# A change to a kernel

A Trainium2 kernel in Tile for eight cores. Each change is traced through the code before it is run; then its result is given, and at the end why.

## The inputs

From the reference program:

~~~python
kernel_name = 'mk_adj_preln_d4_adj_r2_de08dc'
~~~

The reference program's inputs, by name, type and shape, before any split over the cores:

~~~text
x: bfloat16 [8, 1024, 256]
adj: bfloat16 [1024, 1024]
L0_gnn_weight: bfloat16 [256, 256]
L0_gnn_bias: bfloat16 [256]
L1_gnn_weight: bfloat16 [256, 256]
L1_gnn_bias: bfloat16 [256]
L2_gnn_w_qkv: bfloat16 [256, 768]
L2_gnn_w_proj: bfloat16 [256, 256]
L2_gnn_b_proj: bfloat16 [256]
L2_gnn_ln_gamma: bfloat16 [256]
L2_gnn_ln_beta: bfloat16 [256]
L3_gnn_Wq: bfloat16 [256, 256]
L3_gnn_bq: bfloat16 [256]
L3_gnn_Wk: bfloat16 [256, 256]
L3_gnn_bk: bfloat16 [256]
L3_gnn_Wv: bfloat16 [256, 256]
L3_gnn_bv: bfloat16 [256]
L3_gnn_Wo: bfloat16 [256, 256]
L3_gnn_bo: bfloat16 [256]
~~~

## The kernel

This version passes the check below. Lines that stand in the diff are not repeated here, as marked.

~~~python
from concourse import mybir
import concourse.bass as bass
from concourse.masks import make_identity
F32 = mybir.dt.float32
BF = mybir.dt.bfloat16
AF = mybir.ActivationFunctionType
ALU = mybir.AluOpType
AX = mybir.AxisListType
NT = 8
H2 = 512
SCALE = 32.0 ** -0.5
LAG = 3
def input_shard_spec():
    return {"x": (("core_a", "core_b", "hbm"), None, None)}
def kernel(tc, ins, outs):
    nc = tc.nc
    with (
        tc.sbuf_pool(name="c", bufs=1) as c,
        tc.sbuf_pool(name="w", bufs=2) as w,
        tc.sbuf_pool(name="pp", bufs=3) as pp,
        tc.psum_pool(name="ps", bufs=3) as ps,
        tc.psum_pool(name="po", bufs=1) as po,
    ):
        nc.scalar.preload_act_table_set("natural_log_exp_and_others")
        def const(shape, dt, name, tag=None, bufs=1):
            return c.tile(shape, dt, name=name, tag=tag or name, bufs=bufs)
        x_bf = const([128, NT, 256], BF, "x_bf")
        nc.sync.dma_start(out=x_bf[:], in_=ins["x"][0].rearrange("(p t) d -> p t d", t=NT))
        adj = const([128, NT, 1024], BF, "adj", "A")
        adj_src = ins["adj"][:, :].rearrange("(p t) m -> p t m", t=NT)
        for t in range(NT):
            (nc.scalar if t % 2 == 0 else nc.sync).dma_start(out=adj[:, t, :], in_=adj_src[:, t, :])
        ident = const([128, 128], BF, "ident")
        make_identity(nc, ident[:])
        ones = const([128, 128], BF, "ones")
        nc.gpsimd.memset(ones[:], 1.0)
        zeros = const([128, 512], BF, "zeros")
        nc.vector.memset(zeros[:], 0.0)
        eps = const([128, 1], F32, "eps")
        nc.gpsimd.memset(eps[:], 1e-5)
        mhalf = const([128, 4], F32, "mhalf")
        nc.gpsimd.memset(mhalf[:], -0.5)
        def load_w(name, ncols):
            t_ = const([128, 2, ncols], BF, "W" + name)
            nc.sync.dma_start(out=t_[:], in_=ins[name][:, :].rearrange("(k p) o -> p k o", p=128))
            return t_
        def load_bc(name):
# ... lines 48 to 57 stand in the diff
            f_ = const([128, 2], F32, "F" + name)
# ... lines 59 to 70 stand in the diff
        Wk = load_w("L3_gnn_Wk", 256)
        Wv = load_w("L3_gnn_Wv", 256)
# ... lines 73 to 80 stand in the diff
            n = len(srcs)
            st = w.tile([128, n, 6], F32, name="st" + tag)
            mv = w.tile([128, n, 2], F32, name="mv" + tag)
            for i in range(n):
                nc.vector.bn_stats(st[:, i, :], srcs[i])
            for i in range(n):
                nc.vector.bn_aggr(mv[:, i, :], st[:, i, :])
            rs = w.tile([128, n], F32, name="rs" + tag)
            nc.scalar.activation(rs[:], mv[:, :, 1], AF.Ln, bias=eps[:])
            nc.scalar.activation(rs[:], rs[:], AF.Exp, scale=-0.5)
            if rowscale is not None:
                nc.vector.tensor_tensor(rs[:], rs[:], rowscale, op=ALU.mult)
            nb = w.tile([128, n], F32, name="nb" + tag)
            nc.vector.scalar_tensor_tensor(nb[:], mv[:, :, 0], -1.0, rs[:], op0=ALU.mult, op1=ALU.mult)
            return rs, nb
        def ln_stats(srcs, tag):
            n = len(srcs)
            st = w.tile([128, n, 6], F32, name="st" + tag)
            mv = w.tile([128, n, 2], F32, name="mv" + tag)
            for i in range(n):
                nc.vector.bn_stats(st[:, i, :], srcs[i])
            for i in range(n):
                nc.vector.bn_aggr(mv[:, i, :], st[:, i, :])
            rs = w.tile([128, n], F32, name="rs" + tag)
            nc.gpsimd.tensor_scalar(rs[:], mv[:, :, 1], 1e-5, None, op0=ALU.add)
            nc.gpsimd.tensor_tensor(rs[:], rs[:], mhalf[:, 0:n], op=ALU.pow)
            return mv, rs
        def ln_bias(mv, rs, tag):
            nb = w.tile([128, mv.shape[1]], F32, name="nb" + tag)
            nc.vector.scalar_tensor_tensor(nb[:], mv[:, :, 0], -1.0, rs[:], op0=ALU.mult, op1=ALU.mult)
            return nb
        def ln_relu(src, dst, hf, rowscale=None, steady=False):
            ts = range(hf * 4, hf * 4 + 4)
            rs, nb = ln_coeffs([src[:, t, :] for t in ts], "h", None if rowscale is None else rowscale[:, hf * 4 : hf * 4 + 4])
            for i, t in enumerate(ts):
                sc, bi = rs[:, i : i + 1], nb[:, i : i + 1]
                if steady:
                    eng = nc.gpsimd if i % 2 else nc.vector
                    eng.tensor_scalar(dst[:, t, :], src[:, t, :], sc, bi, op0=ALU.mult, op1=ALU.add)
                elif i % 2 == 0:
                    nc.scalar.activation(dst[:, t, :], src[:, t, :], AF.Relu, scale=sc, bias=bi)
                else:
                    nc.vector.tensor_scalar(dst[:, t, :], src[:, t, :], sc, bi, op0=ALU.mult, op1=ALU.add)
                    nc.vector.tensor_scalar(dst[:, t, :], dst[:, t, :], 0.0, None, op0=ALU.max)
        evac_i = [0]
        def evac(dst, src, both=True):
            evac_i[0] += 1
            if both and evac_i[0] % 2:
                nc.scalar.activation(dst, src, AF.Copy)
# ... lines 130 to 136 stand in the diff
        ET = const([128, NT, 1024], BF, "ET")
        x1 = const([128, NT, 256], F32, "x1", "xx", 2)
        x1b = x1
        h1 = const([128, NT, 256], BF, "h1", "hh", 2)
        x2 = const([128, NT, 256], F32, "x2", "xx", 2)
        x2b = x2
        rdeg = const([128, NT], F32, "rdeg")
        dpos = const([128, NT], F32, "dpos")
        def transpose_adj(t0):
            tp = psum(BF)
            for a in range(2):
                blk = adj[:, t0 + a, :].rearrange("p (q s) -> p s q", s=NT)
                for s in range(NT):
                    nc.tensor.transpose(tp[:, a, s * 128 : (s + 1) * 128], blk[:, s, :], ident[:])
            return tp
        def adj_evac(t0, tp):
            for a in range(2):
                t = t0 + a
                dst, src = adjT[:, :, t * 128 : (t + 1) * 128], tp[:, a, :].rearrange("p (s q) -> p s q", s=NT)
                if a == 0:
                    nc.scalar.activation(dst, src, AF.Copy)
                else:
                    nc.vector.tensor_copy(dst, src)
        def degree(t):
            junk = w.tile([128, 1024], BF, name="junk", tag="df")
            nc.scalar.activation(junk[:], adj[:, t, :], AF.Copy, accum_out=deg[:, t : t + 1])
        def row_max():
            n = 512
            src = adj
            while n >= 64:
                nc.vector.tensor_tensor(ET[:, :, 0:n], src[:, :, 0:n], src[:, :, n : 2 * n], op=ALU.max)
                src = ET
                n //= 2
            nc.vector.reduce_max(amx[:].unsqueeze(2), ET[:, :, 0:64], axis=AX.X)
        def mask_rows(t):
            nc.vector.tensor_scalar(maskT[:, t, :], adjT[:, t, :], 0.0, None, op0=ALU.not_equal)
        def e_diff(t):
            nc.vector.tensor_scalar(adj[:, t, :], adj[:, t, :], amx[:, t : t + 1], None, op0=ALU.subtract)
        def e_rows(t):
            tp = po.tile([128, 1024], BF, name="O" if t % 2 else "Z")
            blk = adj[:, t, :].rearrange("p (q s) -> p s q", s=NT)
            for s in range(NT):
                nc.tensor.transpose(tp[:, s * 128 : (s + 1) * 128], blk[:, s, :], ident[:])
            nc.scalar.activation(ET[:, :, t * 128 : (t + 1) * 128], tp[:].rearrange("p (s q) -> p s q", s=NT), AF.Exp, scale=1e9)
        def y_mm(yp, h, nh, ms, ds=(0, 1)):
            for d in ds:
                for m in ms:
                    nc.tensor.matmul(
                        yp[:, d, :], lhsT=h[:, m, d * 128 : (d + 1) * 128], rhs=adjT[:, m, nh * H2 : (nh + 1) * H2],
                        start=(m == 0), stop=(m == NT - 1),
                    )
        def y_evac(yp, act=False):
            yT = w.tile([128, 2, 512], BF, name="yT")
            if act:
                nc.scalar.activation(yT[:, 0, :], yp[:, 0, :], AF.Copy)
            else:
# ... lines 193 to 213 stand in the diff
                nc.vector.scalar_tensor_tensor(
                    x2[:, t, :], zp[:, i // 2, (i % 2) * 256 : (i % 2 + 1) * 256], rdeg[:, t : t + 1], x1b[:, t, :], op0=ALU.mult, op1=ALU.add
                )
        def ln1(hf):
# ... lines 218 to 275 stand in the diff
            tps.append(transpose_adj(2))
            ln_relu(x_bf, h0, 1)
            adj_evac(2, tps[1])
            for t in (4, 6):
                adj_evac(t, transpose_adj(t))
            for t in range(5):
                degree(t)
            yp0, yp1 = psum(), psum()
            y_mm(yp0, h0, 0, range(8))
            row_max()
            yT0 = y_evac(yp0)
# ... lines 287 to 293 stand in the diff
            nc.scalar.activation(rdeg[:], rdeg[:], AF.Exp, scale=-0.5)
            nc.vector.tensor_tensor(rdeg[:], rdeg[:], dpos[:], op=ALU.mult)
            for t in range(0, 4):
                e_diff(t)
            fin0(0, zp0)
# ... lines 299 to 305 stand in the diff
                y_mm(yps[nh], h1, nh, range(4))
            fin0(1, zp1)
            ln1(1)
            y_mm(yps[0], h1, 0, range(4, 8))
            y_mm(yps[1], h1, 1, range(4, 8))
            for t in range(4, NT):
                e_diff(t)
            e_rows(1)
# ... lines 314 to 526 stand in the diff
~~~

## The check

Each version is built for the chip and then run in the instruction-level simulator with its race detector on. The run must end, and the outputs must be finite and agree with the reference within bounds. A version can fail by a data race, a semaphore race, a deadlock, NaN or inf, wrong values, a read of memory that it has not written, or a refusal by the build. The simulator fills memory that was never written with NaN and refuses most reads of bytes that still belong to an earlier tile. Tile gives a tile its slot at its first write; tiles of one tag take their slots in the order in which the code first writes them, while other ready work may be reordered; a deadlock over slots is found when the kernel is built.

## Change 1, to the kernel above

~~~diff
--- before.py
+++ after.py
@@ -48,10 +48,6 @@
             t_ = const([128, 256], BF, "B" + name)
             nc.sync.dma_start(out=t_[:], in_=ins[name][:].unsqueeze(0).broadcast_to([128, 256]))
             return t_
-        def load_row(name):
-            t_ = const([1, 256], BF, "R" + name)
-            nc.sync.dma_start(out=t_[:], in_=ins[name][:].unsqueeze(0))
-            return t_
         def load_col(name):
             t_ = const([128, 2], BF, "C" + name)
             nc.sync.dma_start(out=t_[:], in_=ins[name][:].rearrange("(k p) -> p k", p=128))
@@ -59,12 +55,12 @@
             nc.gpsimd.tensor_copy(f_[:], t_[:])
             return f_
         W0 = load_w("L0_gnn_weight", 256)
-        b0 = load_row("L0_gnn_bias")
+        b0 = load_bc("L0_gnn_bias")
         W1 = load_w("L1_gnn_weight", 256)
         b1 = load_bc("L1_gnn_bias")
         Wqkv = load_w("L2_gnn_w_qkv", 768)
         Wp = load_w("L2_gnn_w_proj", 256)
-        bp = load_row("L2_gnn_b_proj")
+        bp = load_bc("L2_gnn_b_proj")
         gam = load_bc("L2_gnn_ln_gamma")
         bet = load_bc("L2_gnn_ln_beta")
         Wq = load_w("L3_gnn_Wq", 256)
@@ -73,8 +69,8 @@
         Wo = load_w("L3_gnn_Wo", 256)
         bq = load_col("L3_gnn_bq")
         bk = load_col("L3_gnn_bk")
-        bv = load_row("L3_gnn_bv")
-        bo = load_row("L3_gnn_bo")
+        bv = load_bc("L3_gnn_bv")
+        bo = load_bc("L3_gnn_bo")
         def psum(dt=F32):
             return ps.tile([128, 2, 512 if dt == F32 else 1024], dt, name="S", tag="S")
         def ln_coeffs(srcs, tag, rowscale=None):
@@ -130,7 +126,7 @@
             else:
                 nc.vector.tensor_copy(dst, src)
         h0 = const([128, NT, 256], BF, "h0", "hh", 2)
-        adjT = const([128, NT, 1024], BF, "adjT")
+        adjT = const([128, NT, 1024], BF, "adjT", "AT")
         deg = const([128, NT], F32, "deg")
         maskT = const([128, NT, 1024], BF, "maskT", "M")
         amx = const([128, NT], F32, "amx")
@@ -193,21 +189,18 @@
                 nc.vector.tensor_copy(yT[:, 0, :], yp[:, 0, :])
             nc.scalar.activation(yT[:, 1, :], yp[:, 1, :], AF.Copy)
             return yT
-        def gconv_z(yT, W, nh, brow):
+        def gconv_z(yT, W, nh):
             zp = psum()
             for i in range(4):
                 o_ = zp[:, i // 2, (i % 2) * 256 : (i % 2 + 1) * 256]
                 for d in range(2):
-                    nc.tensor.matmul(o_, lhsT=yT[:, d, i * 128 : (i + 1) * 128], rhs=W[:, d, :], start=(d == 0), stop=(d == 1 and brow is None))
-                if brow is not None:
-                    nc.tensor.matmul(o_, lhsT=ones[0:1, :], rhs=brow[0:1, :], start=False, stop=True)
+                    nc.tensor.matmul(o_, lhsT=yT[:, d, i * 128 : (i + 1) * 128], rhs=W[:, d, :], start=(d == 0), stop=(d == 1))
             return zp
         def fin0(nh, zp):
             for a in range(2):
                 t = nh * 4 + a * 2
-                nc.vector.tensor_tensor(
-                    x1[:, t : t + 2, :].rearrange("p t d -> p (t d)"), zp[:, a, :], x_bf[:, t : t + 2, :].rearrange("p t d -> p (t d)"), op=ALU.add
-                )
+                dst = x1[:, t : t + 2, :].rearrange("p t d -> p (t d)")
+                nc.vector.tensor_tensor(dst, zp[:, a, :], dst, op=ALU.add)
         def fin1(nh, zp):
             for i in range(4):
                 t = nh * 4 + i
@@ -218,58 +211,44 @@
             ln_relu(x1, h1, hf, rowscale=rdeg)
             for t in range(hf * 4, hf * 4 + 4):
                 nc.gpsimd.tensor_tensor(x1b[:, t, :], x1[:, t, :], b1[:], op=ALU.add)
-        def qkv(hbuf, T, t0, nt, wq, wk, wv, cols, bvrow, relu, both):
-            hT, QT, KT, V = T
-            n = nt * 128
-            ns = slice(t0 * 128, t0 * 128 + n)
-            def do_t():
-                tp = psum(BF)
-                for d in range(2):
-                    for i in range(nt):
-                        nc.tensor.transpose(tp[:, d, i * 128 : (i + 1) * 128], hbuf[:, t0 + i, d * 128 : (d + 1) * 128], ident[:])
-                for d in range(2):
-                    if relu:
-                        nc.vector.tensor_scalar(hT[:, d, ns], tp[:, d, 0:n], 0.0, None, op0=ALU.max)
-                    else:
-                        evac(hT[:, d, ns], tp[:, d, 0:n], both)
-            def do_qk(dst, wt, bi):
+        def qkv2_first():
+            hT, QT, KT, V = T2
+            tp = psum(BF)
+            for d in range(2):
+                for i in range(4):
+                    nc.tensor.transpose(tp[:, d, i * 128 : (i + 1) * 128], h2[:, i, d * 128 : (d + 1) * 128], ident[:])
+            for d in range(2):
+                evac(hT[:, d, 0:H2], tp[:, d, 0:512])
+            for dst, c0 in ((KT, 256), (QT, 0)):
                 qp = psum()
                 for g in range(2):
                     for d in range(2):
-                        nc.tensor.matmul(qp[:, g, 0:n], lhsT=wt(d)[:, g * 128 : (g + 1) * 128], rhs=hT[:, d, ns], start=(d == 0), stop=(d == 1))
+                        nc.tensor.matmul(
+                            qp[:, g, :], lhsT=Wqkv[:, d, c0 + g * 128 : c0 + (g + 1) * 128], rhs=hT[:, d, 0:H2], start=(d == 0), stop=(d == 1)
+                        )
                 for g in range(2):
-                    if cols is None:
-                        evac(dst[:, g, ns], qp[:, g, 0:n], both)
-                    else:
-                        nc.vector.tensor_scalar(dst[:, g, ns], qp[:, g, 0:n], cols[bi][:, g : g + 1], None, op0=ALU.add)
-            def do_v():
-                vp = psum()
-                for i in range(nt):
-                    t = t0 + i
-                    o_ = vp[:, i // 2, (i % 2) * 256 : (i % 2 + 1) * 256]
-                    for d in range(2):
-                        nc.tensor.matmul(o_, lhsT=hT[:, d, t * 128 : (t + 1) * 128], rhs=wv(d), start=(d == 0), stop=(d == 1 and bvrow is None))
-                    if bvrow is not None:
-                        nc.tensor.matmul(o_, lhsT=ones[0:1, :], rhs=bvrow[0:1, :], start=False, stop=True)
-                for a in range(nt // 2):
-                    evac(V[:, t0 + a * 2 : t0 + a * 2 + 2, :].rearrange("p t d -> p (t d)"), vp[:, a, :], both)
-            return [do_t, lambda: do_qk(KT, wk, 1), lambda: do_qk(QT, wq, 0), do_v]
-        def qkv_tiles(tag):
-            return (
-                const([128, 2, 1024], BF, "hT" + tag, "hT", 1), const([128, 2, 1024], BF, "QT" + tag, "QT", 2),
-                const([128, 2, 1024], BF, "KT" + tag, "KT", 2), const([128, NT, 256], BF, "V" + tag, "V", 2),
-            )
+                    evac(dst[:, g, 0:H2], qp[:, g, :])
+            vp = psum()
+            for i in range(4):
+                for d in range(2):
+                    nc.tensor.matmul(
+                        vp[:, i // 2, (i % 2) * 256 : (i % 2 + 1) * 256], lhsT=hT[:, d, i * 128 : (i + 1) * 128], rhs=Wqkv[:, d, 512:768],
+                        start=(d == 0), stop=(d == 1),
+                    )
+            for a in range(2):
+                evac(V[:, a * 2 : a * 2 + 2, :].rearrange("p t d -> p (t d)"), vp[:, a, :])
         h2 = const([128, NT, 256], BF, "h2", "hh", 2)
-        T2 = qkv_tiles("2")
-        side = []
-        unit_i = [0]
-        def qkv2(hf):
-            return qkv(h2, T2, hf * 4, 4, lambda d: Wqkv[:, d, 0:256], lambda d: Wqkv[:, d, 256:512], lambda d: Wqkv[:, d, 512:768], None, None, hf == 1, hf == 0)
+        T2 = (
+            const([128, 2, 1024], BF, "hT2", "hT"), const([128, 2, 1024], BF, "QT2"),
+            const([128, 2, 1024], BF, "KT2"), const([128, NT, 256], BF, "V2"),
+        )
         ET_ = mybir.EngineType
         with tc.manual_schedule(engines={ET_.PE, ET_.DVE, ET_.Activation}):
             warm = psum()
             for i in range(8):
                 nc.tensor.matmul(warm[:, i % 2, :], lhsT=ones[:], rhs=zeros[:], start=True, stop=True)
+            for t in range(NT):
+                nc.gpsimd.tensor_tensor(x1[:, t, :], x_bf[:, t, :], b0[:], op=ALU.add)
             tps = [transpose_adj(0)]
             ln_relu(x_bf, h0, 0)
             adj_evac(0, tps[0])
@@ -287,7 +266,7 @@
             y_mm(yp1, h0, 1, range(8), (0,))
             for t in range(5, 8):
                 degree(t)
-            zp0 = gconv_z(yT0, W0, 0, b0)
+            zp0 = gconv_z(yT0, W0, 0)
             nc.vector.tensor_scalar(dpos[:], deg[:], 0.0, None, op0=ALU.is_gt)
             nc.vector.tensor_scalar(rdeg[:], deg[:], 1e-18, None, op0=ALU.max)
             nc.scalar.activation(rdeg[:], rdeg[:], AF.Ln)
@@ -299,7 +278,7 @@
             y_mm(yp1, h0, 1, range(8), (1,))
             yT1 = y_evac(yp1, True)
             ln1(0)
-            zp1 = gconv_z(yT1, W0, 1, b0)
+            zp1 = gconv_z(yT1, W0, 1)
             e_rows(0)
             yps = [psum(), psum()]
             for nh in range(2):
@@ -314,213 +293,387 @@
             for t in range(NT):
                 mask_rows(t)
             yT0 = y_evac(yps[0])
-            zp0 = gconv_z(yT0, W1, 0, None)
+            zp0 = gconv_z(yT0, W1, 0)
             yT1 = y_evac(yps[1], True)
             fin1(0, zp0)
-            zp1 = gconv_z(yT1, W1, 1, None)
+            zp1 = gconv_z(yT1, W1, 1)
             ln_relu(x2, h2, 0)
             fin1(1, zp1)
             for t in range(2, NT):
                 e_rows(t)
-            fs = qkv2(0)
-            fs[0]()
-            fs[1]()
-            fs[2]()
-            fs[3]()
+            qkv2_first()
             mv, rs = ln_stats([x2[:, t, :] for t in range(4, 8)], "t4")
             nb = ln_bias(mv, rs, "t4")
             for i in range(4):
                 t = 4 + i
                 nc.vector.tensor_scalar(h2[:, t, :], x2[:, t, :], rs[:, i : i + 1], nb[:, i : i + 1], op0=ALU.mult, op1=ALU.add)
-        for i, f in enumerate(qkv2(1)):
-            side.append((7 + 2 * i, f))
-        for t in range(NT):
-            nc.gpsimd.tensor_tensor(x2b[:, t, :], x2[:, t, :], bet[:], op=ALU.add)
+        PE, ACT, DVE, POOL = "PE", "ACT", "DVE", "POOL"
+        class Slots:
+            def __init__(self, tiles):
+                self.free = [(0.0, i, t_) for i, t_ in enumerate(tiles)]
+            def when(self):
+                return min(self.free)[0] if self.free else None
+            def take(self):
+                it = min(self.free)
+                self.free.remove(it)
+                return it
+        class Hold:
+            def __init__(self, slots, readers):
+                self.slots, self.readers, self.until, self.item = slots, readers, 0.0, None
+            @property
+            def tile(self):
+                return self.item[2]
+        class Task:
+            def __init__(self, engs, fn, deps=(), prio=0, takes=(), gives=(), rule=None):
+                self.__dict__.update(locals())
+                self.end = None
+                self.eng = None
+                tasks.append(self)
+        tasks = []
+        clock = {PE: 0.0, ACT: 0.0, DVE: 0.0, POOL: 0.0}
+        handles = {PE: nc.tensor, ACT: nc.scalar, DVE: nc.vector, POOL: nc.gpsimd}
+        def start_time(k, e):
+            t_ = clock[e]
+            for d in k.deps:
+                if d.end is None:
+                    return None
+                t_ = max(t_, d.end + (0.2 if d.eng != e else 0.0 if e == PE else 0.12))
+            for h in k.takes:
+                w_ = h.slots.when()
+                if w_ is None:
+                    return None
+                t_ = max(t_, w_ + 0.2)
+            if k.rule is not None and not k.rule(k, e, t_):
+                return None
+            return t_
+        def run_schedule():
+            while tasks:
+                best = None
+                opts = {}
+                for k in tasks:
+                    for e, dur in k.engs:
+                        st = start_time(k, e)
+                        if st is not None:
+                            opts.setdefault(e, []).append((st, k, dur))
+                            if best is None or st < best[0]:
+                                best = (st, e)
+                st, e = best
+                _, _, i = min((k.prio, s_, i) for i, (s_, k, d) in enumerate(opts[e]) if s_ <= st + 0.1)
+                st, k, dur = opts[e][i]
+                for h in k.takes:
+                    h.item = h.slots.take()
+                k.end = st + dur
+                k.eng = e
+                clock[e] = k.end
+                k.fn(handles[e])
+                for h in k.gives:
+                    h.readers -= 1
+                    h.until = max(h.until, k.end)
+                    if h.readers == 0:
+                        h.slots.free.append((h.until, h.item[1], h.item[2]))
+                tasks.remove(k)
         x3 = const([128, NT, 256], F32, "x3", "xx", 2)
         h3 = const([128, NT, 256], BF, "h3", "hh", 2)
-        T3 = qkv_tiles("3")
-        def proj(OT, Wt, brow, nt):
-            op_ = psum()
-            for i in range(nt):
-                o_ = op_[:, i // 2, (i % 2) * 256 : (i % 2 + 1) * 256]
+        T3all = const([128, 8, 1024], BF, "T3all", "AT")
+        T3 = (
+            const([128, 2, 1024], BF, "hT3", "hT"), T3all[:, 0:2, :], T3all[:, 2:4, :],
+            T3all[:, 4:6, :].rearrange("p a (t d) -> p (a t) d", d=256),
+        )
+        NPM = 24
+        PSUM_S = Slots([psum() for _ in range(3)])
+        PMS = Slots([pp.tile([128, 2, 512], BF, name="PM%d" % i, tag="PM%d" % i, bufs=1) for i in range(NPM)])
+        O, Z = po.tile([128, 512], F32, name="O"), po.tile([128, 512], F32, name="Z")
+        def projections(h_src, dep, T, t0, wk, wq, wv, cols, bvt, relu, K, Q, Vd):
+            hT, QT, KT, V = T
+            ns = slice(t0 * 128, t0 * 128 + 256)
+            s1, s2, s3 = Hold(PSUM_S, 1), Hold(PSUM_S, 2), Hold(PSUM_S, 1)
+            def tr(_):
+                tp = s1.tile[:].bitcast(BF)
+                for d in range(2):
+                    for i in range(2):
+                        nc.tensor.transpose(tp[:, 0, (d * 2 + i) * 128 : (d * 2 + i + 1) * 128], h_src[:, t0 + i, d * 128 : (d + 1) * 128], ident[:])
+            def tr_ev(_):
+                src = s1.tile[:].bitcast(BF)[:, 0, 0:512].rearrange("p (d n) -> p d n", d=2)
+                if relu:
+                    nc.vector.tensor_scalar(hT[:, :, ns], src, 0.0, None, op0=ALU.max)
+                else:
+                    nc.vector.tensor_copy(hT[:, :, ns], src)
+            def kq(_):
+                for a, wt in enumerate((wk, wq)):
+                    for g in range(2):
+                        for d in range(2):
+                            nc.tensor.matmul(
+                                s2.tile[:, a, g * 256 : (g + 1) * 256], lhsT=wt(d)[:, g * 128 : (g + 1) * 128], rhs=hT[:, d, ns],
+                                start=(d == 0), stop=(d == 1),
+                            )
+            def kq_ev(a, dst):
+                def f(_):
+                    src = s2.tile[:, a, :].rearrange("p (g n) -> p g n", g=2)
+                    if cols is None:
+                        nc.vector.tensor_copy(dst[:, :, ns], src)
+                    else:
+                        nc.vector.tensor_tensor(dst[:, :, ns], src, cols[a][:].unsqueeze(2).broadcast_to([128, 2, 256]), op=ALU.add)
+                return f
+            def v(_):
+                for i in range(2):
+                    for d in range(2):
+                        nc.tensor.matmul(
+                            s3.tile[:, 0, i * 256 : (i + 1) * 256], lhsT=hT[:, d, (t0 + i) * 128 : (t0 + i + 1) * 128], rhs=wv(d),
+                            start=(d == 0), stop=(d == 1),
+                        )
+            def v_ev(_):
+                src = s3.tile[:, 0, :].rearrange("p (t d) -> p t d", t=2)
+                if bvt is None:
+                    nc.vector.tensor_copy(V[:, t0 : t0 + 2, :], src)
+                else:
+                    nc.vector.tensor_tensor(V[:, t0 : t0 + 2, :], src, bvt[:].unsqueeze(1).broadcast_to([128, 2, 256]), op=ALU.add)
+            k = Task([(PE, 0.4)], tr, [dep], 1000, [s1])
+            k = kt_ = Task([(DVE, 0.35)], tr_ev, [k], 1, gives=[s1])
+            k = Task([(PE, 1.1)], kq, [k], 1000, [s2])
+            ke = Task([(DVE, 0.6)], kq_ev(0, KT), [k], 1, gives=[s2])
+            qe = Task([(DVE, 0.6)], kq_ev(1, QT), [k], 1, gives=[s2])
+            k = Task([(PE, 0.6)], v, [kt_], 1001, [s3])
+            ve = Task([(DVE, 0.6)], v_ev, [k], 1, gives=[s3])
+            for t in (t0, t0 + 1):
+                K[t], Q[t], Vd[t] = ke, qe, ve
+        class Done:
+            def __init__(self, end, eng):
+                self.end, self.eng = end, eng
+        x2b_done = {}
+        for t in range(NT):
+            x2b_done[t] = Task([(POOL, 0.63)], lambda _, t=t: nc.gpsimd.tensor_tensor(x2b[:, t, :], x2[:, t, :], bet[:], op=ALU.add), [], 5)
+        K2, Q2, V2d = {}, {}, {}
+        for t in range(4):
+            K2[t] = Q2[t] = V2d[t] = Done(0.0, DVE)
+        for t0 in (4, 6):
+            projections(
+                h2, Done(2.5, DVE), T2, t0, lambda d: Wqkv[:, d, 256:512], lambda d: Wqkv[:, d, 0:256], lambda d: Wqkv[:, d, 512:768],
+                None, None, False, K2, Q2, V2d,
+            )
+        K3, Q3, V3d = {}, {}, {}
+        class Pass:
+            pass
+        order = []
+        sent = []
+        def pv_pass():
+            for p in order:
+                if p.pv_left:
+                    return p
+            return None
+        def make_passes(T, K, Q, Vd, mask, t0, nt, groups, tail):
+            hT, QT, KT, V = T
+            nq = nt * 128
+            q0 = t0 * 128
+            OT = []
+            ps2 = []
+            for g in range(2):
+                p = Pass()
+                p.pv_left = NT
+                p.cnt = 0
+                p.out = 0
+                p.pvs = []
+                ps2.append(p)
+                order.append(p)
+            prev = {ps2[0]: order[-3] if len(order) > 2 else None, ps2[1]: ps2[0]}
+            def add_step(p, g, kts):
+                nk = len(kts)
+                pms = [Hold(PMS, 1), Hold(PMS, 1)]
+                masks = []
+                for hp in range(2):
+                    sh = Hold(PSUM_S, 1)
+                    pm = pms[hp]
+                    def smm(_, hp=hp, sh=sh):
+                        p.out += 1
+                        for jj in range(2):
+                            j = hp * 2 + jj
+                            sl = slice(32 * j, 32 * j + 32)
+                            for ki, kt in enumerate(kts):
+                                nc.tensor.matmul(
+                                    sh.tile[:, jj, ki * nq : (ki + 1) * nq], lhsT=KT[sl, g, kt * 128 : (kt + 1) * 128],
+                                    rhs=QT[sl, g, q0 : q0 + nq], start=True, stop=True,
+                                )
+                    def ex(_, sh=sh, pm=pm):
+                        nc.scalar.activation(pm.tile[:], sh.tile[:], AF.Exp, scale=SCALE)
+                    def mk(eng, pm=pm):
+                        m_ = mask[:, kts[0] : kts[-1] + 1, q0 : q0 + nq].unsqueeze(1).broadcast_to([128, 2, nk, nq])
+                        v_ = pm.tile[:].rearrange("p a (k q) -> p a k q", k=nk)
+                        eng.tensor_tensor(v_, v_, m_, op=ALU.mult)
+                    def may(k_, e, t_):
+                        cur = pv_pass()
+                        return cur is p or sum(q_.out for q_ in order if q_ is not cur) < NPM - 12
+                    n_s[0] += 1
+                    a = Task([(PE, 0.33)], smm, [K[t] for t in kts] + [Q[t0 + i] for i in range(nt)], n_s[0], [sh, pm], rule=may)
+                    b = Task([(ACT, 0.904)], ex, [a], n_s[0], gives=[sh])
+                    c_ = Task([(DVE, 0.61), (POOL, 2.08)], mk, [b], 3000 + n_s[0], rule=mask_rule)
+                    c_.is_mask = True
+                    masks.append(c_)
+                def pv(_):
+                    for ki, kt in enumerate(kts):
+                        for dst, is_o in ((O, True), (Z, False)):
+                            for j in range(4):
+                                hh = g * 4 + j
+                                sl = slice(32 * j, 32 * j + 32)
+                                nc.tensor.matmul(
+                                    dst[sl, 0:nq], lhsT=V[:, kt, hh * 32 : hh * 32 + 32] if is_o else ones[:, 0:32],
+                                    rhs=pms[j // 2].tile[:, j % 2, ki * nq : (ki + 1) * nq],
+                                    start=(p.cnt == 0), stop=(p.cnt == NT - 1),
+                                )
+                        p.cnt += 1
+                    p.out -= 2
+                    p.pv_left -= nk
+                def turn(k_, e, t_):
+                    return pv_pass() is p
+                deps = masks + [Vd[t] for t in kts]
+                if prev[p] is not None:
+                    deps.append(prev[p].norm)
+                p.pvs.append(Task([(PE, 0.62)], pv, deps, 2000 + n_s[0], gives=pms, rule=turn))
+            def add_norm(p, g):
+                nb_ = nq // 32
+                big = nq / 512.0
+                st = {}
+                def n0(_):
+                    st["zt"] = w.tile([128, 512], F32, name="zt", bufs=1)
+                    nc.vector.transpose(st["zt"][:, 0:nq], Z[:, 0:nq])
+                def n1(_):
+                    st["rzs"] = w.tile([128, 16], F32, name="rzs")
+                    nc.vector.reciprocal(st["rzs"][:, 0:nb_], st["zt"][:, 0:nq].rearrange("p (b r) -> p b r", r=32)[:, :, 0])
+                def n2(_):
+                    st["rz"] = w.tile([128, 512], F32, name="rz", bufs=1)
+                    nc.vector.transpose(st["rz"][:, 0:nq], st["rzs"][:, 0:nb_].unsqueeze(2).broadcast_to([128, nb_, 32]))
+                def n3(_):
+                    if not OT:
+                        OT.append(w.tile([128, 2, 512], BF, name="OT"))
+                    nc.vector.tensor_tensor(OT[0][:, g, 0:nq], O[:, 0:nq], st["rz"][:, 0:nq], op=ALU.mult)
+                k = Task([(DVE, 0.06 + 0.54 * big)], n0, list(p.pvs), 0)
+                k = Task([(DVE, 0.17)], n1, [k], 0)
+                k = Task([(DVE, 0.06 + 0.54 * big)], n2, [k], 0)
+                p.norm = Task([(DVE, 0.06 + 0.54 * big)], n3, [k], 0)
+            for g in range(2):
+                add_norm(ps2[g], g)
+            for gr in groups:
                 for g in range(2):
-                    nc.tensor.matmul(o_, lhsT=OT[:, g, i * 128 : (i + 1) * 128], rhs=Wt[:, g, :], start=(g == 0), stop=False)
-                nc.tensor.matmul(o_, lhsT=ones[0:1, :], rhs=brow[0:1, :], start=False, stop=True)
-            return [op_]
-        ready = set()
-        def later(*steps):
-            u = unit_i[0]
-            for du, f in steps:
-                u += du
-                side.append((u, f))
-        def tail2(t0, nt, OT):
+                    for kts in gr:
+                        add_step(ps2[g], g, kts)
+            for i in range(0, nt, 2):
+                tail(t0 + i, OT, i, [ps2[0].norm, ps2[1].norm])
+        n_s = [0]
+        def mask_rule(k, e, t_):
+            if e == DVE:
+                return True
+            if sent:
+                return False
+            older = [m for m in tasks if getattr(m, "is_mask", False) and m.deps[0].end is not None and m.deps[0].end <= t_ and m.prio < k.prio]
+            return len(older) >= 1
+        def ln_tasks(src, mid, deps, tag):
             k = {}
-            tag = "t%d" % nt
-            def p0():
-                ops = proj(OT, Wp, bp, nt)
-                o = w.tile([128, 4, 256], BF, name="to", bufs=1)[:, 0:nt, :]
-                for a in range(nt // 2):
-                    nc.vector.tensor_copy(o[:, 2 * a : 2 * a + 2, :].rearrange("p t d -> p (t d)"), ops[0][:, a, :])
-                k["mv"], k["rs"] = ln_stats([o[:, i, :] for i in range(nt)], tag)
-                s1 = w.tile([128, 4, 256], F32, name="ts", bufs=1)[:, 0:nt, :]
-                for i in range(nt):
-                    nc.gpsimd.tensor_tensor(s1[:, i, :], o[:, i, :], x2b[:, t0 + i, :], op=ALU.add)
-                k["o"], k["s1"] = o, s1
-            def p1():
-                o, s1, rs = k["o"], k["s1"], k["rs"]
-                nb = ln_bias(k["mv"], rs, tag)
-                for i in range(nt):
-                    nc.vector.tensor_scalar(o[:, i, :], o[:, i, :], rs[:, i : i + 1], nb[:, i : i + 1], op0=ALU.mult, op1=ALU.add)
-                nc.vector.tensor_tensor(o, o, gam[:].unsqueeze(1).broadcast_to([128, nt, 256]), op=ALU.mult)
-                nc.vector.tensor_tensor(x3[:, t0 : t0 + nt, :], s1, o, op=ALU.add)
-                k["mv"], k["rs"] = ln_stats([x3[:, t0 + i, :] for i in range(nt)], tag)
-            def p2():
-                rs = k["rs"]
-                nb = ln_bias(k["mv"], rs, tag)
-                for i in range(nt):
-                    eng = nc.gpsimd if i % 2 else nc.vector
-                    eng.tensor_scalar(h3[:, t0 + i, :], x3[:, t0 + i, :], rs[:, i : i + 1], nb[:, i : i + 1], op0=ALU.mult, op1=ALU.add)
-            fs = qkv(h3, T3, t0, nt, lambda d: Wq[:, d, :], lambda d: Wk[:, d, :], lambda d: Wv[:, d, :], (bq, bk), bv, True, False)
-            later((2, p0), (nt // 2 + 2, p1), (nt // 2 + 2, p2), (2, fs[0]), (1, fs[1]), (1, fs[2]), (1, lambda: (fs[3](), ready.update(range(t0, t0 + nt)))))
-        everyB = []
-        def tail3(t0, nt, OT):
-            later((3, lambda: tail3_a(t0, nt, OT)))
-        def tail3_a(t0, nt, OT):
-            ops = proj(OT, Wo, bo, nt)
-            mine = w.tile([128, nt, 256], BF, name="mine%d" % nt)
-            for a in range(nt // 2):
-                nc.vector.tensor_tensor(mine[:, 2 * a : 2 * a + 2, :].rearrange("p t d -> p (t d)"), ops[0][:, a, :],
-                    x3[:, t0 + 2 * a : t0 + 2 * a + 2, :].rearrange("p t d -> p (t d)"), op=ALU.add)
-            if t0 == 0:
-                every = const([128, 8, nt * 256], BF, "everyA", "A")
-            else:
-                if t0 == 4:
-                    everyB.append(const([128, 2, 8, 512], BF, "everyB", "M"))
-                every = everyB[0][:, t0 // 2 - 2]
-            with tc.collective(replica_groups=[list(range(8))], shared_outs=[every[:]], sems=1) as cc:
-                (recv,) = cc.sems
-                cc.remote_dma_broadcast_einops(
-                    every[:], mine[:].rearrange("p a b -> p (a b)"), remote_sem=recv, repeat="R p f -> S p R f"
+            def stats(_):
+                st = w.tile([128, 2, 6], F32, name="st" + tag)
+                k["mv"] = w.tile([128, 2, 2], F32, name="mv" + tag)
+                for i in range(2):
+                    nc.vector.bn_stats(st[:, i, :], src(i))
+                for i in range(2):
+                    nc.vector.bn_aggr(k["mv"][:, i, :], st[:, i, :])
+            def rstd(_):
+                k["rs"] = w.tile([128, 2], F32, name="rs" + tag)
+                nc.gpsimd.tensor_scalar(k["rs"][:], k["mv"][:, :, 1], 1e-5, None, op0=ALU.add)
+                nc.gpsimd.tensor_tensor(k["rs"][:], k["rs"][:], mhalf[:, 0:2], op=ALU.pow)
+            def bias(_):
+                k["nb"] = w.tile([128, 2], F32, name="nb" + tag)
+                nc.vector.scalar_tensor_tensor(k["nb"][:], k["mv"][:, :, 0], -1.0, k["rs"][:], op0=ALU.mult, op1=ALU.mult)
+            a = Task([(DVE, 0.95)], stats, deps, 2)
+            b = Task([(POOL, 0.95)], rstd, [a], 0)
+            return Task([(DVE, 0.08)], bias, [b], 2), k
+        def proj(slot, OT, i, Wt):
+            for a in range(2):
+                for g in range(2):
+                    nc.tensor.matmul(
+                        slot.tile[:, 0, a * 256 : (a + 1) * 256], lhsT=OT[0][:, g, (i + a) * 128 : (i + a + 1) * 128], rhs=Wt[:, g, :],
+                        start=(g == 0), stop=(g == 1),
+                    )
+        def tail2(t0, OT, i, deps):
+            sl = Hold(PSUM_S, 1)
+            r = {}
+            def ev(_):
+                r["o"] = w.tile([128, 2, 256], BF, name="to")
+                nc.vector.tensor_tensor(
+                    r["o"][:], sl.tile[:, 0, :].rearrange("p (t d) -> p t d", t=2), bp[:].unsqueeze(1).broadcast_to([128, 2, 256]), op=ALU.add
                 )
-                cc.wait_inc(recv, 16, acquire=[every[:]])
-            dst = outs[0][:, :, :].rearrange("r (p t) d -> p r t d", t=NT)
-            for r in range(8):
-                (nc.sync if r % 2 else nc.scalar).dma_start(
-                    out=dst[:, r, t0 : t0 + nt, :].rearrange("p t d -> p (t d)"), in_=every[:, r, :],
+            def s1(_):
+                r["s"] = w.tile([128, 2, 256], F32, name="ts")
+                nc.gpsimd.tensor_tensor(r["s"][:], r["o"][:], x2b[:, t0 : t0 + 2, :], op=ALU.add)
+            def norm(_):
+                for a in range(2):
+                    nc.vector.tensor_scalar(
+                        r["u"][:, a, :], r["o"][:, a, :], k1["rs"][:, a : a + 1], k1["nb"][:, a : a + 1], op0=ALU.mult, op1=ALU.add
+                    )
+            def norm_(_):
+                r["u"] = w.tile([128, 2, 256], BF, name="tu")
+                norm(_)
+            def gamma(_):
+                nc.vector.tensor_tensor(r["u"][:], r["u"][:], gam[:].unsqueeze(1).broadcast_to([128, 2, 256]), op=ALU.mult)
+            def addx(_):
+                nc.vector.tensor_tensor(x3[:, t0 : t0 + 2, :], r["s"][:], r["u"][:], op=ALU.add)
+            def h3n(_):
+                for a in range(2):
+                    nc.vector.tensor_scalar(
+                        h3[:, t0 + a, :], x3[:, t0 + a, :], k2["rs"][:, a : a + 1], k2["nb"][:, a : a + 1], op0=ALU.mult, op1=ALU.add
+                    )
+            def addbo(_):
+                nc.gpsimd.tensor_tensor(x3[:, t0 : t0 + 2, :], x3[:, t0 : t0 + 2, :], bo[:].unsqueeze(1).broadcast_to([128, 2, 256]), op=ALU.add)
+            a = Task([(PE, 0.55)], lambda _: proj(sl, OT, i, Wp), deps, 1000, [sl])
+            e = Task([(DVE, 0.6)], ev, [a], 1, gives=[sl])
+            t1, k1 = ln_tasks(lambda j: r["o"][:, j, :], None, [e], "a")
+            ts = Task([(POOL, 1.2)], s1, [e, x2b_done[t0], x2b_done[t0 + 1]], 1)
+            a = Task([(DVE, 0.52)], norm_, [t1], 2)
+            a = Task([(DVE, 0.36)], gamma, [a], 2)
+            a = Task([(DVE, 0.6)], addx, [a, ts], 2)
+            t2, k2 = ln_tasks(lambda j: x3[:, t0 + j, :], None, [a], "b")
+            hk = Task([(DVE, 0.65)], h3n, [t2], 2)
+            bo_done[t0] = Task([(POOL, 1.2)], addbo, [hk], 5)
+            projections(h3, hk, T3, t0, lambda d: Wk[:, d, :], lambda d: Wq[:, d, :], lambda d: Wv[:, d, :], (bk, bq), bv, True, K3, Q3, V3d)
+        bo_done = {}
+        mines = {}
+        every_b = []
+        def tail3(t0, OT, i, deps):
+            sl = Hold(PSUM_S, 1)
+            c0, nt = (0, 4) if t0 < 4 else (t0, 2)
+            def ev(_):
+                if c0 not in mines:
+                    mines[c0] = w.tile([128, nt, 256], BF, name="mine%d" % nt)
+                nc.vector.tensor_tensor(
+                    mines[c0][:, t0 - c0 : t0 - c0 + 2, :], sl.tile[:, 0, :].rearrange("p (t d) -> p t d", t=2), x3[:, t0 : t0 + 2, :], op=ALU.add
                 )
-        class Pass:
-            def __init__(self, T, mask, tail, t0, nt, g, shared):
-                self.__dict__.update(locals())
-                self.cnt = 0
-                self.O = None
-        backlog = []
-        def emit_exp(ps_, kts, hp):
-            hT, QT, KT, V = ps_.T
-            q0, nq = ps_.t0 * 128, ps_.nt * 128
-            g = ps_.g
-            S = psum()
-            for jj in range(2):
-                j = hp * 2 + jj
-                sl = slice(32 * j, 32 * j + 32)
-                for ki, kt in enumerate(kts):
-                    nc.tensor.matmul(
-                        S[:, jj, ki * nq : (ki + 1) * nq], lhsT=KT[sl, g, kt * 128 : (kt + 1) * 128], rhs=QT[sl, g, q0 : q0 + nq],
-                        start=True, stop=True,
+            def send(_):
+                sent.append(t0)
+                mine = mines[c0]
+                if c0 == 0:
+                    every = const([128, 8, nt * 256], BF, "everyA", "A")
+                else:
+                    if c0 == 4:
+                        every_b.append(const([128, 2, 8, 512], BF, "everyB", "M"))
+                    every = every_b[0][:, c0 // 2 - 2]
+                with tc.collective(replica_groups=[list(range(8))], shared_outs=[every[:]], sems=1) as cc:
+                    (recv,) = cc.sems
+                    cc.remote_dma_broadcast_einops(
+                        every[:], mine[:].rearrange("p a b -> p (a b)"), remote_sem=recv, repeat="R p f -> S p R f"
                     )
-            PM = pp.tile([128, 2, 512], BF, name="PM", bufs=20)
-            nc.scalar.activation(PM[:], S[:], AF.Exp, scale=SCALE)
-            eng = nc.gpsimd if unit_i[0] % 4 == 2 else nc.vector
-            nk = len(kts)
-            mk = ps_.mask[:, kts[0] : kts[-1] + 1, q0 : q0 + nq].unsqueeze(1).broadcast_to([128, 2, nk, nq])
-            pm = PM[:].rearrange("p a (k q) -> p a k q", k=nk)
-            eng.tensor_tensor(pm, pm, mk, op=ALU.mult)
-            return PM
-        def emit_pv(ps_, kts, PMs):
-            hT, QT, KT, V = ps_.T
-            nq = ps_.nt * 128
-            if ps_.O is None:
-                ps_.O = po.tile([128, 512], F32, name="O")
-                ps_.Z = po.tile([128, 512], F32, name="Z")
-            for ki, kt in enumerate(kts):
-                for dst, is_o in ((ps_.O, True), (ps_.Z, False)):
-                    for j in range(4):
-                        hh = ps_.g * 4 + j
-                        sl = slice(32 * j, 32 * j + 32)
-                        nc.tensor.matmul(
-                            dst[sl, 0:nq], lhsT=V[:, kt, hh * 32 : hh * 32 + 32] if is_o else ones[:, 0:32],
-                            rhs=PMs[j // 2][:, j % 2, ki * nq : (ki + 1) * nq],
-                            start=(ps_.cnt == 0), stop=(ps_.cnt == NT - 1),
-                        )
-                ps_.cnt += 1
-            if ps_.cnt == NT:
-                nb_ = nq // 32
-                zt = w.tile([128, 512], F32, name="zt", bufs=1)
-                rzs = w.tile([128, 16], F32, name="rzs")
-                rz = w.tile([128, 512], F32, name="rz", bufs=1)
-                nc.vector.transpose(zt[:, 0:nq], ps_.Z[:, 0:nq])
-                nc.vector.reciprocal(rzs[:, 0:nb_], zt[:, 0:nq].rearrange("p (b r) -> p b r", r=32)[:, :, 0])
-                nc.vector.transpose(rz[:, 0:nq], rzs[:, 0:nb_].unsqueeze(2).broadcast_to([128, nb_, 32]))
-                OT = ps_.shared
-                nc.vector.tensor_tensor(OT[:, ps_.g, 0:nq], ps_.O[:, 0:nq], rz[:, 0:nq], op=ALU.mult)
-                if ps_.g == 1:
-                    ps_.tail(ps_.t0, ps_.nt, OT)
-        def mk_pair(T, mask, tail, t0, nt):
-            OT = w.tile([128, 2, 512], BF, name="OT")
-            return [Pass(T, mask, tail, t0, nt, g, OT) for g in range(2)]
-        units = []
-        def add(ps_, kt_groups):
-            for kts in kt_groups:
-                units.append((ps_, kts))
+                    cc.wait_inc(recv, 16, acquire=[every[:]])
+                dst = outs[0][:, :, :].rearrange("r (p t) d -> p r t d", t=NT)
+                for r_ in range(8):
+                    (nc.scalar if c0 == 6 and r_ % 2 else nc.sync).dma_start(
+                        out=dst[:, r_, c0 : c0 + nt, :].rearrange("p t d -> p (t d)"), in_=every[:, r_, :],
+                    )
+            a = Task([(PE, 0.55)], lambda _: proj(sl, OT, i, Wo), deps, 1000, [sl])
+            e = Task([(DVE, 0.6)], ev, [a, bo_done[t0]], 1, gives=[sl])
+            if t0 + 2 == c0 + nt:
+                Task([(POOL, 1.0)], send, [e], 4)
         full = [[k] for k in range(8)]
         pairs = [[k, k + 1] for k in range(0, 8, 2)]
-        a0, a1 = mk_pair(T2, maskT, tail2, 0, 4)
-        add(a0, full[:4]); add(a1, full[:4]); add(a0, full[4:]); add(a1, full[4:])
+        make_passes(T2, K2, Q2, V2d, maskT, 0, 4, [full[:4], full[4:]], tail2)
         for t0 in (4, 6):
-            a0, a1 = mk_pair(T2, maskT, tail2, t0, 2)
-            add(a0, pairs); add(a1, pairs)
-        a0, a1 = mk_pair(T3, ET, tail3, 0, 4)
-        for ks in (full[:4], full[4:6], full[6:]):
-            add(a0, ks); add(a1, ks)
+            make_passes(T2, K2, Q2, V2d, maskT, t0, 2, [pairs], tail2)
+        make_passes(T3, K3, Q3, V3d, ET, 0, 4, [full[:4], full[4:6], full[6:]], tail3)
         for t0 in (4, 6):
-            a0, a1 = mk_pair(T3, ET, tail3, t0, 2)
-            add(a0, pairs); add(a1, pairs)
-        active = [None]
-        step_i = [0]
-        hold = [0]
-        def drain(limit, most):
-            for _ in range(most):
-                sel = None
-                for i, (ps_, kts, PMs, st) in enumerate(backlog):
-                    if active[0] is ps_ or (active[0] is None and step_i[0] >= hold[0]):
-                        sel = i
-                        break
-                if sel is None or backlog[sel][3] > step_i[0] - limit:
-                    return False
-                ps_, kts, PMs, st = backlog.pop(sel)
-                active[0] = ps_
-                emit_pv(ps_, kts, PMs)
-                if ps_.cnt == NT:
-                    active[0] = None
-                    hold[0] = step_i[0] + 2
-            return True
-        def run_side(upto):
-            while side and min(s_[0] for s_ in side) <= upto:
-                i = min(range(len(side)), key=lambda k: side[k][0])
-                side.pop(i)[1]()
+            make_passes(T3, K3, Q3, V3d, ET, t0, 2, [pairs], tail3)
         with tc.manual_schedule(engines={ET_.PE, ET_.DVE, ET_.Activation, ET_.Pool}):
-            for ps_, kts in units:
-                PMs = []
-                for hp in range(2):
-                    run_side(unit_i[0])
-                    while ps_.T is T3 and not ready.issuperset(kts):
-                        run_side(min(s_[0] for s_ in side))
-                    PMs.append(emit_exp(ps_, kts, hp))
-                    unit_i[0] += 1
-                backlog.append((ps_, kts, PMs, step_i[0]))
-                drain(3, 2)
-                step_i[0] += 1
-            while backlog:
-                hold[0] = 0
-                step_i[0] += 8
-                drain(0, 1)
-            run_side(1 << 30)
+            run_schedule()
~~~

### Trace

1. Hunks in order.
   - `load_row` is removed. `b0`, `bp`, `bv`, `bo` become `load_bc` tiles [128,256] BF.
   - `adjT` gets tag "AT".
   - `gconv_z` loses its bias row. `fin0` becomes in place on `x1`.
   - `qkv` becomes `qkv2_first` (tiles 0 to 3) and `projections` (two tiles at a time). QT2, KT2 and V2 get one buffer each.
   - `x1` is pre-filled on Pool with x + b0.
   - `Slots`, `Hold`, `Task` and `run_schedule` replace the unit loop and emit instructions in a simulated order.
   - `T3all` takes tag "AT"; 24 PM tiles have a tag each; three "S" tiles and one `O` and one `Z` are held for the whole second block.
   - `make_passes`, `ln_tasks`, `tail2` and `tail3` replace the old passes and tails.

2. `x1`. The Pool loop writes `x1[:, t, :] = x_bf + b0`, and `fin0` then does `dst = zp + dst`. The old path added b0 through `ones[0:1, :]` in PSUM. The value is the same, with one PSUM input per VectorE instruction. Tile orders the Pool write before the VectorE read through the tile itself. Closed.

3. Space. PM was 20 × 2 KiB = 40 KiB and is now 24 × 2 KiB = 48 KiB. QT, KT and V drop from two buffers of 4 KiB to one, giving back 12 KiB. "tu" adds 2 × 1 KiB. "to" goes from 1 × 2 KiB to 2 × 1 KiB, and "ts" from 1 × 4 KiB to 2 × 2 KiB. A row tile already cost 512 bytes on all partitions. The net is about −2 KiB, so no growth. PSUM: three tiles of two banks, plus `O` and `Z` of one bank each, are 8 banks, which the Trainium skill gives as the whole of PSUM.

4. Shared tags. `T3all` [128,8,1024] BF is 16 KiB, the size of `adjT`, whose printed reads (`y_mm`, `mask_rows`) stand in the first block. `T3all[:, 4:6, :]` split with d=256 gives [128,8,256], as V needs. "hT3" takes the slot of "hT2", whose last reads are the `kq` and `v` tasks of the h2 projections. On the intended order those come before tail 2. Closed, provided that order holds.

5. Weight order in `projections(h_src, dep, T, t0, wk, wq, wv, cols, ...)`. For T2, `Wqkv[:, d, 256:512]` is wk and 0:256 is wq, as before. For T3, `(bk, bq)` is indexed by a in (wk, wq): a=0 is bk on KT. Correct.

6. Is ReLU kept on h2? The old `qkv2(hf)` passed `hf == 1` as `relu`, so tiles 4 to 7 were clamped at the transpose's evacuation. Those tiles are written in the first block by `nc.vector.tensor_scalar(h2[:, t, :], ..., op0=ALU.mult, op1=ALU.add)`, with no max. The new call for `t0 in (4, 6)` ends `None, None, False, K2, Q2, V2d`, so `relu` is False and `tr_ev` takes `nc.vector.tensor_copy(hT[:, :, ns], src)`. No other printed line clamps them. `qkv2_first` copies tiles 0 to 3, which `ln_relu(x2, h2, 0)` has clamped. So half of the keys, queries and values of layer 2 come from unclamped inputs: finite but wrong.

7. The scheduler's dependencies. `start_time` uses `k.deps`, `k.takes` and `k.rule` only. For the first pair, `make_passes` sets `p.pvs = []` for both passes and then runs, in this order:
   - `for g in range(2): add_norm(ps2[g], g)`
   - `for gr in groups:` … `add_step(ps2[g], g, kts)`
   
   Only `add_step` appends: `p.pvs.append(Task([(PE, 0.62)], pv, ...))`.

8. What does the norm chain wait for? `add_norm` builds `Task([(DVE, 0.06 + 0.54 * big)], n0, list(p.pvs), 0)`. At that call `p.pvs` is empty, and `list(...)` copies it, so `n0.deps` is `[]` for good. Appending later to `p.pvs` does not reach the copy, and `self.__dict__.update(locals())` stores the copy. `n0` has no `rule` and no `takes`. Could another condition hold it back? `turn` and `may` are attached only to `pv` and `smm`; none to `n0`.

9. First trips of `run_schedule`. All clocks are 0.0. The eight `x2b` tasks offer Pool at 0.0. `n0` of all twelve passes (six pairs of two) offers DVE at `clock[DVE] = 0.0` with prio 0. Since `best` changes only on a strictly smaller start, Pool is taken first and its clock goes to 0.63. Next, DVE at 0.0 is best: `smm` on tiles 0 to 3 starts no earlier than 0.2, because `Done(0.0, DVE)` adds 0.2 on another engine. The minimum on DVE is `n0` of the first pass, nq = 512. It emits `nc.vector.transpose(st["zt"][:, 0:nq], Z[:, 0:nq])`.

10. Who has written `Z` by then? The tile `Z` is made by `po.tile([128, 512], F32, name="Z")` just before. Its only writer is `nc.tensor.matmul(dst[sl, 0:nq], ...)` inside `pv`. A `pv` task needs its masks, which need `ex`, which needs `smm`. None of these has been emitted at DVE time 0.0. So the read of `Z` comes first in emission order, and Tile by itself makes no semaphore here toward a write not yet traced. The bank last held `e_rows` data of the earlier "Z" tile. The read therefore meets a tile with no content of its own.

11. A middle trip and the last. At 0.6 the next prio-0 DVE tasks are the other `n0` and the `n1` of the first pass; `n3` then reads `O`, equally unwritten. Every pass's norm is emitted this way, ahead of its own `pv`. The gate `deps.append(prev[p].norm)` is satisfied at once, and `tail2`'s `proj` follows on an `OT` made from nothing. This also breaks the order that step 4 relied on.

12. Remaining places. In `tail3` the send depends only on the second `ev` of a chunk. On the intended timing the first has the earlier start, or the lower index on a tie, at equal prio. The new `cols[a][:].unsqueeze(2).broadcast_to(...)` operand is SBUF beside one PSUM input, which is legal. "everyA" (16 KiB) fits the slot of `adj`.

13. Weighing. Two faults stand: the lost ReLU on h2 tiles 4 to 7, and the norm chain with an empty dependency list. The second comes first and is certain, since the emission order is computed by fixed numbers in the code. The first instruction of the second block on VectorE reads `Z` before any `pv` writes it. The forecast is a refused read of memory that was never written or still belongs to the earlier tile. The lost ReLU would show only if the run got further. Some risk remains that the builder stops the unwritten tile under another name.

Verdict before the run: it reads memory that it has not written, or goes out of bounds (chance of passing: 2 in 100).

### Result

The version deadlocked.

~~~text
concourse.bass_interp.DeadlockException: Deadlock detected!
Tile zt_746 (needed by I-747, InstStreamTranspose from kernel.py::536) is waiting for a slot of tag 'zt' (without tag= or offset=, a tile's tag is its name) of pool 'w' (bufs=1); all of that tag's slots are held by zt_740.
If the tiles on a line above must be live at the same time, raise bufs= for their tag or give some of them another tag.
Core 0, ins I-753, InstReciprocal from kernel.py::539 deadlocked waiting for instruction I-747, InstStreamTranspose from kernel.py::536 to start in instruction I-753
Core 0, ins I-756, InstReciprocal from kernel.py::539 deadlocked waiting for instruction I-747, InstStreamTranspose from kernel.py::536 to complete in instruction I-756
Core 0, ins I-756, InstReciprocal from kernel.py::539 deadlocked waiting for instruction I-753, InstReciprocal from kernel.py::539 to start in instruction I-756
Core 0, ins I-758, InstStreamTranspose from kernel.py::542 deadlocked waiting for instruction I-753, InstReciprocal from kernel.py::539 to complete in instruction I-758
Core 0, ins I-758, InstStreamTranspose from kernel.py::542 deadlocked waiting for instruction I-756, InstReciprocal from kernel.py::539 to start in instruction I-758
Core 0, ins I-764, InstStreamTranspose from kernel.py::542 deadlocked waiting for instruction I-758, InstStreamTranspose from kernel.py::542 to start in instruction I-764
Core 0, ins I-770, InstTensorTensor from kernel.py::546 deadlocked waiting for instruction I-758, InstStreamTranspose from kernel.py::542 to complete in instruction I-770
Core 0, ins I-770, InstTensorTensor from kernel.py::546 deadlocked waiting for instruction I-764, InstStreamTranspose from kernel.py::542 to start in instruction I-770
Core 0, ins I-772, InstTensorTensor from kernels/tile_own_81cf7
~~~

## Trying a fix

Step 8 found it: with `n0.deps` empty, `zt_746` of I-747 wants the one 'zt' slot that `zt_740` holds, and I-753 queues ahead of its release. The norm must see the later-filled `p.pvs`. Step 6's lost ReLU is mended too. The message is cut.

~~~diff
--- before.py
+++ after.py
@@ -449,5 +449,5 @@
             projections(
                 h2, Done(2.5, DVE), T2, t0, lambda d: Wqkv[:, d, 256:512], lambda d: Wqkv[:, d, 0:256], lambda d: Wqkv[:, d, 512:768],
-                None, None, False, K2, Q2, V2d,
+                None, None, True, K2, Q2, V2d,
             )
         K3, Q3, V3d = {}, {}, {}
@@ -545,5 +545,5 @@
                         OT.append(w.tile([128, 2, 512], BF, name="OT"))
                     nc.vector.tensor_tensor(OT[0][:, g, 0:nq], O[:, 0:nq], st["rz"][:, 0:nq], op=ALU.mult)
-                k = Task([(DVE, 0.06 + 0.54 * big)], n0, list(p.pvs), 0)
+                k = Task([(DVE, 0.06 + 0.54 * big)], n0, p.pvs, 0)
                 k = Task([(DVE, 0.17)], n1, [k], 0)
                 k = Task([(DVE, 0.06 + 0.54 * big)], n2, [k], 0)
~~~

`start_time` now walks the shared list, full when `run_schedule` runs, so each `n0` follows its pass's `pv` tasks, and the next pass waits for `norm`. One 'zt' slot then suffices, and `Z` and `O` are written before they are read. `True` restores the clamp on h2 tiles 4 to 7. No space is added. The risk is the new emission order: a two-buffer tail tag taken a third time too early, or a stalled schedule. Neither looks likely. Chance of passing: 88 in 100.

The patched version deadlocked.

~~~text
concourse.bass_interp.DeadlockException: Deadlock detected!
Tile to_1482 (needed by I-1483, InstTensorTensor from kernel.py::598) is waiting for a slot of tag 'to' (without tag= or offset=, a tile's tag is its name) of pool 'w' (bufs=2); all of that tag's slots are held by to_1468, to_1478.
If the tiles on a line above must be live at the same time, raise bufs= for their tag or give some of them another tag.
Core 0, ins I-1504, InstBNStats from kernel.py::573 deadlocked waiting for instruction I-1483, InstTensorTensor from kernel.py::598 to start in instruction I-1504
Core 0, ins I-1505, InstBNStats from kernel.py::573 deadlocked waiting for instruction I-1504, InstBNStats from kernel.py::573 to start in instruction I-1505
Core 0, ins I-1506, InstBNStatsAggregate from kernel.py::575 deadlocked waiting for instruction I-1504, InstBNStats from kernel.py::573 to complete in instruction I-1506
[cut]
~~~

### A second try, on top of the first

The first fault is gone: 'zt' is no longer named, and one that it hid shows. `to_1482` of I-1483 wants a third slot of the two-buffer tag 'to' while `to_1468` and `to_1478` are held. `tail2` runs four times. Its `proj` has priority 1000, while `smm` has the smaller `n_s[0]` and takes each freed PSUM slot, so projections likely pile up until the scores run out. Then three `ev` are emitted before `norm_` of the first tail, a later VectorE instruction and the last reader there. `run_schedule` counts PSUM and PM slots, not these tags. A repair can bound the live tails: the projection two tails later waits for `h3n`, which covers 'ts', 'tu' and the statistics too, without space. Priority 0 in both tails also frees 'OT' early. The message is cut.

~~~diff
--- before.py
+++ after.py
@@ -591,4 +591,5 @@
                         start=(g == 0), stop=(g == 1),
                     )
+        h3_done = {}
         def tail2(t0, OT, i, deps):
             sl = Hold(PSUM_S, 1)
@@ -621,5 +622,7 @@
             def addbo(_):
                 nc.gpsimd.tensor_tensor(x3[:, t0 : t0 + 2, :], x3[:, t0 : t0 + 2, :], bo[:].unsqueeze(1).broadcast_to([128, 2, 256]), op=ALU.add)
-            a = Task([(PE, 0.55)], lambda _: proj(sl, OT, i, Wp), deps, 1000, [sl])
+            if t0 >= 4:
+                deps = deps + [h3_done[t0 - 4]]
+            a = Task([(PE, 0.55)], lambda _: proj(sl, OT, i, Wp), deps, 0, [sl])
             e = Task([(DVE, 0.6)], ev, [a], 1, gives=[sl])
             t1, k1 = ln_tasks(lambda j: r["o"][:, j, :], None, [e], "a")
@@ -629,5 +632,5 @@
             a = Task([(DVE, 0.6)], addx, [a, ts], 2)
             t2, k2 = ln_tasks(lambda j: x3[:, t0 + j, :], None, [a], "b")
-            hk = Task([(DVE, 0.65)], h3n, [t2], 2)
+            hk = h3_done[t0] = Task([(DVE, 0.65)], h3n, [t2], 2)
             bo_done[t0] = Task([(POOL, 1.2)], addbo, [hk], 5)
             projections(h3, hk, T3, t0, lambda d: Wk[:, d, :], lambda d: Wq[:, d, :], lambda d: Wv[:, d, :], (bk, bq), bv, True, K3, Q3, V3d)
@@ -664,5 +667,5 @@
                         out=dst[:, r_, c0 : c0 + nt, :].rearrange("p t d -> p (t d)"), in_=every[:, r_, :],
                     )
-            a = Task([(PE, 0.55)], lambda _: proj(sl, OT, i, Wo), deps, 1000, [sl])
+            a = Task([(PE, 0.55)], lambda _: proj(sl, OT, i, Wo), deps, 0, [sl])
             e = Task([(DVE, 0.6)], ev, [a, bo_done[t0]], 1, gives=[sl])
             if t0 + 2 == c0 + nt:
~~~

At most two tails now own 'to', 'ts', 'tu' and the statistics tiles at once, since tail 4 waits for tail 0 and tail 6 for tail 2. No wait points forward, so the task graph stays free of cycles, and no byte is added. Priority 0 has the two 'OT' buffers read soon after they are filled. The risks are an 'OT' still held when the third pair wants it, and a fault in the collective part that the deadlocks have hidden. Chance of passing: 80 in 100.

The patched version passed the check.

The run confirms that both deadlocks are gone and the values agree; it was not run on a chip. The patch cures the fault for the check. The third tail's output projection now waits for the first tail's `h3n`, and the fourth's for the second's; the output projections also go ahead of the scores that are ready with them. The guard and the two priorities were not tested apart. In the first try, "I-753 queues ahead of its release" is false: I-753 is the read that frees `zt_740`. 'OT' still has no slot count in `run_schedule`.

## Why change 1 failed

The rule is the message's: a tile waits until its tag's slot is free, and under `tc.manual_schedule` an instruction on the listed engines keeps its emitted place. A reader on the writer's own engine that frees the slot must therefore be emitted before the write that needs it.

Before the change, `emit_pv` emitted transpose, reciprocal and transpose together, so a pass freed `zt` before the next pass wrote it. `tail2` used `later` to space its parts.

The second choice on DVE shows the cycle. The first pass's `n0` ends at 0.6, and its `n1` can start only at 0.6 + 0.12 = 0.72. The window `s_ <= st + 0.1` ends at 0.7, so the second pass's `n0` is emitted next, although `zt` has `bufs=1`. `rz`, also `bufs=1`, was open to the same order.

The second fault follows the same rule with two slots: a third 'to' write needs the VectorE readers of one of the two tiles that hold the slots emitted before it.

On a chip. The build stops while the instructions are being ordered, so no program exists and nothing reaches a chip.

The trace in hindsight. Steps 7 and 8 found the root of the first deadlock. Step 11 then went wrong: "At 0.6 the next prio-0 DVE tasks are the other `n0` and the `n1` of the first pass". `n1` starts at 0.72 and the window ends at 0.7, so only other `n0` tasks qualify. No step asked how many `zt` slots exist, although `bufs=1` is printed in `n0`.

Step 13 ranked the unwritten read of `Z` first. That read is indeed emitted before any `pv`, but the build stopped over the slot before any simulation. The page of the check says that slot deadlocks are found when the kernel is built, which settled the ranking.

Step 3 counted the two buffers of "to" as space only, and no step asked how many of the four tails could be live at once. The second run answered that.

Step 6's lost ReLU was never run alone; the patched version has `True` there.

To carry over. When code emits instructions through its own scheduler, check whether dependency lists are copied before they are filled. Then replay its choices on each engine against the slot count of every tag that the scheduler does not count itself, not only those with `bufs=1`. A slot cycle found in the build comes before any fault that only the simulator can see, and one slot cycle can hide another.
